# A change to a kernel

A Trainium2 kernel in raw Bass. Each change is traced through the code before it is run; then its result is given, and at the end why.

## The inputs

From the reference program:

~~~python
kernel_name = 'mk_seq_postln_d1_jaxref_r8_57fcf7'
~~~

The reference program's inputs, by name, type and shape:

~~~text
L0_attn_x: float32 [8, 1024, 128]
L0_attn_W_up: float32 [128, 512]
L0_attn_conv_w: float32 [4, 256]
L0_attn_conv_b: float32 [256]
L0_attn_Wq: float32 [64, 4, 4]
L0_attn_Wk: float32 [64, 4, 4]
L0_attn_Wv: float32 [64, 4, 4]
L0_attn_W_ig: float32 [768, 4]
L0_attn_b_ig: float32 [4]
L0_attn_W_fg: float32 [768, 4]
L0_attn_b_fg: float32 [4]
L0_attn_norm_w: float32 [256]
L0_attn_skip: float32 [256]
L0_attn_W_down: float32 [256, 128]
L0_ffn_gate_w: float32 [16, 128]
L0_ffn_ws_in: float32 [128, 128]
L0_ffn_vs_in: float32 [128, 128]
L0_ffn_ws_out: float32 [128, 128]
L0_ffn_e_win: float32 [16, 128, 64]
L0_ffn_e_vin: float32 [16, 128, 64]
L0_ffn_e_wout: float32 [16, 64, 128]
~~~

## The kernel

This version passes the check below. Parts that the changes do not touch are left out, as marked.

~~~python
from contextlib import ExitStack
import concourse.bass as bass
from concourse import mybir
F32 = mybir.dt.float32
F32R = mybir.dt.float32r
BF16 = mybir.dt.bfloat16
ALU = mybir.AluOpType
ACT = mybir.ActivationFunctionType
AX = mybir.AxisListType
P = 128
EPS_MIX = 1e-6
EPS_LN = 1e-5
NEG = -1e30
def mixer_moe_block(nc, x, W_up, conv_w, conv_b, Wq, Wk, Wv, W_ig, b_ig, W_fg, b_fg, norm_w, skip,
                    W_down, gate_w, ws_in, vs_in, ws_out, e_win, e_vin, e_wout, out):
    B, S, E = x.shape
    INNER = W_up.shape[1] // 2
# ... lines 18 to 23 left out
    NX, _, HX = e_win.shape
    NJ = NX * HX // P
    TOPK = 4
    G = 512
    NC = G // P
    HALVES = S // G
    NG = B * HALVES
    CS = S // P
    R = B * NH
    QD = Wq.shape[1]
    EARLY = B // 2
    LATE = HALVES * (B - EARLY)
    assert E == P and INNER == 2 * P and DH == 64 and NH == 4 and HX == 64 and HALVES == 2
    x_g = x.rearrange("b (f k p) e -> (b f) p k e", f=HALVES, p=P)
    out_g = out.rearrange("b (f k p) e -> (b f) p k e", f=HALVES, p=P)
# ... lines 39 to 44 stand in the diff
        def sb(name, shape, dt=F32):
            return ctx.enter_context(nc.sbuf_tensor(name, shape, dt))
        def sem(name):
            return ctx.enter_context(nc.semaphore(name))
        def sems(name, *counts):
            if not counts:
                return sem(name)
            return [sems(f"{name}_{i}", *counts[1:]) for i in range(counts[0])]
        bank = [ctx.enter_context(nc.psum_tensor(f"bank{i}", [P, 512], F32)) for i in range(8)]
        ident = sb("ident", [P, P])
        block_mask = sb("block_mask", [P, P])
        center = sb("center", [P, P])
        pair_rows = sb("pair_rows", [P, NJ, P], F32R)
# ... lines 58 to 63 left out
        gate_rows = sb("gate_rows", [NX, P])
        w_gate = sb("w_gate", [P, NX])
        w_down = sb("w_down", [P, NP, E])
        in_hi = sb("in_hi", [P, 2, NJ + 1, P], F32R)
        in_lo = sb("in_lo", [P, 2, NJ + 1, P], F32R)
        ewout = sb("ewout", [P, NJ, E])
# ... lines 70 to 97 left out
        xa = sb("xa", [P, NP, G])
        silu_z = sb("silu_z", [P, NP, G])
        xT2 = sb("xT2", [P, G])
        keyT = sb("keyT", [P, NP, G])
        vals = sb("vals", [P, NC, NH, DV])
        max_b = sb("max_b", [P, NH, G])
        D = sb("D", [P, 2, 2, 2, NP, P])
        C = sb("C", [P, 2, 2, NP, P])
        inter_w = sb("inter_w", [P, NP, G])
        keys = sb("keys", [P, 2, INNER])
        qs = sb("qs", [P, NP, G])
# ... lines 109 to 140 left out
        mixed = sb("mixed", [P, NP, G])
        y1 = sb("y1", [P, NC, E])
        st1 = sb("st1", [P, NC, 6])
        mv1 = sb("mv1", [P, NC, 2])
        ve1 = sb("ve1", [P, NC])
        rs1 = sb("rs1", [P, NC])
# ... lines 147 to 152 stand in the diff
        w_up = sb1("w_up", [P, 2 * INNER])
        qkv_block = sb1("qkv_block", [P, 3, NP, P])
        rows = sb1("rows", [8, INNER])
        v_center = sb1("v_center", [P, NP, P])
# ... lines 157 to 159 left out
        x_hi = sb1("x_hi", [P, HALVES, G], F32R)
        x_lo = sb1("x_lo", [P, HALVES, G], F32R)
        x_in = sb1("x_in", [P, HALVES, NC, E])
        x_t = sb1("x_t", [P, HALVES, G])
        xm = sb1("xm", [P, HALVES, NP, HALO + G])
        acc = sb1("acc", [P, HALVES, NP, G])
        xact = sb1("xact", [P, HALVES, 2 * NP, G])
        in_w = sb1("in_w", [P, 2, NJ + 1, P])
        pair_f = sb1("pair_f", [P, NJ, P])
        p1.close()
        yT = sb("yT", [P, G])
        yT_hi = sb("yT_hi", [P, G], F32R)
        yT_lo = sb("yT_lo", [P, G], F32R)
        ge = sb("ge", [P, NC, NX])
        ge1 = sb("ge1", [P, NC, NX])
        top = sb("top", [P, NC, 8])
        rest = sb("rest", [P, NC, NX + TOPK])
# ... lines 177 to 184 stand in the diff
        z2 = sb("z2", [P, NC, E])
        st2 = sb("st2", [P, NC, 6])
        mv2 = sb("mv2", [P, NC, 2])
        ve2 = sb("ve2", [P, NC])
        rs2 = sb("rs2", [P, NC])
        out_sb = sb("out_sb", [P, NC, E])
        x_loaded = sems("x_loaded", HALVES)
        xt_mm = sems("xt_mm", HALVES)
        xt_out = sems("xt_out", HALVES)
        x_lo_done = sems("x_lo_done", HALVES)
        up_mm = sems("up_mm", HALVES)
        up_out = sems("up_out", HALVES)
        halo_done = sem("halo_done")
        late_tap_done = sems("late_tap_done", HALVES)
        tap_done = sems("tap_done", HALVES)
        xact_done = sems("xact_done", HALVES)
        xact_stored = sems("xact_stored", HALVES)
        xt_stored = sems("xt_stored", HALVES)
        gate_x_mm = sems("gate_x_mm", HALVES)
        gate_mm = sems("gate_mm", HALVES)
# ... lines 205 to 223 left out
        key_mm, key_out = sems("key_mm", NP), sems("key_out", NP)
        val_mm, val_out = sems("val_mm", 2), sems("val_out", 2)
        qs_done = sem("qs_done")
        skip_done = sem("skip_done")
        score_mm, C_done = sems("score_mm", 2, 2), sems("C_done", 2, 2)
        keytok_mm, keytok_out = sems("keytok_mm", 2), sems("keytok_out", 2)
        u_mm, u_out = sems("u_mm", NC), sems("u_out", NC)
        upd_mm, kept_done, state_done = sems("upd_mm", NC), sems("kept_done", NC), sems("state_done", NC)
        sq_done, ssq_done = sem("sq_done"), sem("ssq_done")
        nrm_done = sems("nrm_done", 4)
        rh_done = sem("rh_done")
        hn_done = sem("hn_done")
        hnT_mm, mixed_done, hs_done = sems("hnT_mm", NP), sems("mixed_done", NP), sems("hs_done", NP)
# ... lines 237 to 241 left out
        yT_hi_done, yT_lo_done = sem("yT_hi_done"), sem("yT_lo_done")
        logit_mm, ge_done = sem("logit_mm"), sem("ge_done")
        route = sem("route")
        combT_mm, combT_out = sem("combT_mm"), sem("combT_out")
# ... lines 246 to 251 stand in the diff
        out_done = sem("out_done")
        def nth(g, per, i):
            return g * per + i + 1
        def alone(eng):
            eng.sem_inc(waited, 1)
        def groups(eng, mix, ffn, ready):
            for g in range(SCAN_GROUPS):
                mix(g, g - 1 if g else None, g % HALVES)
            ready()
            with eng.Fori(SCAN_GROUPS, NG - 2, HALVES) as g:
                mix(g, g - 1, 1)
                mix(g + 1, g, 0)
            mix(NG - 1, NG - 2, 1)
            ffn(NG - 1)
# ... lines 266 to 270 left out
        def taps_by(b, n):
            if isinstance(b, int) and b >= EARLY:
# ... lines 273 to 278 left out
        def prev(eng, s, g, per=1):
            if isinstance(g, int) and g == 0:
                return
            eng.wait_ge(s, g * per)
# ... lines 283 to 285 left out
        def _(sp):
# ... lines 287 to 292 left out
            load(rows[0:TAPS, :], conv_w, vec_in)
            for i, v in ((VB, conv_b), (VN, norm_w), (VS, skip), (VS + 1, skip)):
                load(rows[i:i + 1, :], v.rearrange("(a n) -> a n", a=1), vec_in)
# ... lines 296 to 302 left out
            load(b_i[:], b_ig.rearrange("(h a) -> h a", a=1).partition_broadcast(NC * B), mixer_w_in)
            load(b_f[:], b_fg.rearrange("(h a) -> h a", a=1).partition_broadcast(NC * B), mixer_w_in)
            load(w_down[:], W_down.rearrange("(s p) e -> p s e", p=P), mixer_w_in)
            assert n[0] == MIXER_DMAS, n[0]
            ffn_loads = [(ewout[:], e_wout.rearrange("(j t) h d -> (t h) j d", t=P // HX)), (wsout[:], ws_out)]
            for m, (w, w_shared) in enumerate(((e_win, ws_in), (e_vin, vs_in))):
                ffn_loads += [(in_w[:, m, 1:].rearrange("p j (t h) -> p (j t) h", h=HX), w.rearrange("e d h -> d e h")),
# ... lines 310 to 314 left out
            def phase1(b):
                first, last = isinstance(b, int) and b == 0, isinstance(b, int) and b == B - 1
                for f in range(HALVES):
                    if not last:
                        sp.wait_ge(xt_mm[f], b + 1)
                        sp.dma_start(x_in[:, f], x_g[HALVES * b + HALVES + f]).then_inc(x_loaded[f], 16)
                    if isinstance(b, int) and HALVES * b + f < FFN_DMAS:
# ... lines 322 to 349 left out
            def load_max(g):
                sp.dma_start(max_b[:], max_d[g].rearrange("h t -> (h t)").partition_broadcast(P)).then_inc(max_in, 16)
            def load_inter(g):
                for par in range(2):
                    sp.dma_start(inter_w[par * DH:(par + 1) * DH],
                                 inter_d[g].rearrange("(p two) t -> two p t", two=2)[par].partition_broadcast(DH)
                                 ).then_inc(inter_in, 16)
            def load_xa(g):
                sp.dma_start(xa[:], xact_d[g].rearrange("p (s t) -> p s t", t=G)[:, 0:NP]).then_inc(xa_in, 16)
            def load_z(g):
                sp.dma_start(silu_z[:], xact_d[g].rearrange("p (s t) -> p s t", t=G)[:, NP:]).then_inc(z_in, 16)
            def store_rows(dram, rows, s, f, part):
                by_chunk = dram.rearrange("(b f) h (k t) -> f k b h t", f=HALVES, k=NC)
                n = R // 2
                for k in range(NC):
                    r = k * R + part * n
                    sp.dma_start(by_chunk[f, k, batches(part)], rows[r:r + n, f]).then_inc(s, 16)
# ... lines 367 to 371 left out
            def load_decay(part):
                sp.wait_ge(decay_stored, 16 * (part + 1))
                c = slice(part * EARLY * CS, (part + 1) * EARLY * CS)
                for par in range(2):
                    for p in range(NP):
                        sp.dma_start(decay[par * DH:(par + 1) * DH, p, c],
                                     decay_d[2 * p + par, batches(part)].rearrange("b c -> (b c)").partition_broadcast(DH)
# ... lines 379 to 404 left out
            def mix(g, f, part):
                first = isinstance(g, int) and g == 0
                if isinstance(g, int) and g == 1:
# ... lines 408 to 410 left out
                sp.wait_ge(arg_sub, nth(g, 4, 3))
                if not (isinstance(g, int) and g == NG - 1):
# ... lines 413 to 421 left out
                    elif isinstance(g, int) and g == 2:
                        store_decay(1)
                        store_maxima(1, 0)
                        store_maxima(1, 1)
                        load_decay(1)
# ... lines 427 to 432 stand in the diff
                    for p in range(NP):
                        sp.wait_ge(hs_done[p], g + 1)
# ... lines 435 to 440 stand in the diff
                    sp.wait_ge(y1_done, g + 1)
# ... lines 442 to 454 stand in the diff
            pool.memset(ident[:], 0.0).then_inc(pool_const, 1)
            pool.memset(block_mask[:], 1.0).then_inc(pool_const, 1)
            pool.memset(center[:], -1.0 / DH).then_inc(pool_const, 1)
            pool.memset(pair_f[:], 0.0).then_inc(pool_const, 1)
# ... lines 459 to 461 left out
            pool.affine_select(out=ident[:], in_=ident[:], compare_op=ALU.not_equal, fill=1.0, base=0,
# ... lines 463 to 473 left out
            pool.tensor_tensor(center[:], center[:], ident[:], ALU.add).then_inc(pool_const, 1)
# ... lines 475 to 477 left out
            for m in range(3):
                for s in range(NP):
                    i = pool.tensor_tensor(qkv_block[:, m, s].rearrange("p (b d) -> p b d", d=QD), mask,
                                           qkv_small[:, m, s].unsqueeze(1).to_broadcast([P, P // QD, QD]), ALU.mult)
            i.then_inc(blocks_made, 1)
            halves = pair_f[:].rearrange("r j (t m) -> r j t m", t=P // HX)
            for part in range(2):
                pool.affine_select(out=halves, in_=halves, compare_op=ALU.not_equal, fill=1.0, base=-NX * part,
                                   pattern=[[-2, NJ], [-1, 2], [0, HX]], channel_multiplier=1).then_inc(pool_const, 1)
# ... lines 487 to 491 left out
            for m in range(2):
                pool.wait_ge(in_split, 1 + m)
                pool.tensor_tensor(in_lo[:, m], in_w[:, m], in_hi[:, m].bitcast(F32), ALU.subtract).then_inc(in_split, 1)
            pool.memset(vals[:, :, :, DH:DV], 1.0).then_inc(phase2_const, 1)
            masked = pool.to_reg(NEG)
            def args(g, kp):
# ... lines 498 to 500 left out
                for par in range(2):
                    prev(pool, C_done[kp][par], g)
                    pool.tensor_tensor(
                        D[:, kp, par],
                        a_g.rearrange("p k (s two) -> p two k s", two=2)[:, par, 2 * kp:2 * kp + 2]
                        .unsqueeze(3).to_broadcast([P, 2, NP, P]),
                        max_b[:].rearrange("p (s two) (k t) -> p two k s t", two=2, k=NC)[:, par, 2 * kp:2 * kp + 2],
                        ALU.subtract).then_inc(arg_sub, 1)
                for par in range(2):
                    pool.wait_ge(arg_sub, nth(g, 4, 2 * kp + par))
                    alone(pool)
# ... lines 512 to 516 left out
            def weigh_queries(g):
                pool.wait_ge(xa_in, 16 * (g + 1))
                pool.wait_ge(inter_in, 32 * (g + 1))
                prev(pool, u_mm[NC - 1], g)
                pool.tensor_tensor(qs[:], xa[:], inter_w[:], ALU.mult).then_inc(qs_done, 1)
            def mix(g, f, part):
                dec = decay[:].rearrange("p s (g k) -> p g k s", k=NC)[:, bass.ds(g, 1)].rearrange("p g k s -> p (g k) s")
                for k in range(NC):
                    if k:
                        pool.wait_ge(state_done[k - 1], g + 1)
                    else:
                        prev(pool, state_done[NC - 1], g)
                    if (part, k) in ((0, 0), (1, NC - 1)):
                        pool.sem_inc(kept_done[k], 1)
                    else:
                        pool.tensor_tensor(kept[:], state[:], dec[:, k, :].unsqueeze(2).to_broadcast([P, NP, 2 * DV]),
                                           ALU.mult).then_inc(kept_done[k], 1)
                    if k == 0:
                        prev(pool, down_mm, g)
                        alone(pool)
                    if k < NP:
                        pool.tensor_scalar(mixed[:, k], xa[:, k], vecs[:, k, VS:VS + 1], None, ALU.mult
                                           ).then_inc(skip_done, 1)
                    if k in (2, 3) and not (isinstance(g, int) and g == NG - 1):
                        args(g + 1, k - 2)
                for kp in range(2):
                    c = slice(2 * kp, 2 * kp + 2)
                    pool.wait_ge(nrm_done[3], nth(g, 2, kp))
                    pool.tensor_tensor(r_h[:, c].rearrange("p k h -> p (k h)"), var_h[:, c].rearrange("p k h -> p (k h)"),
                                       half[:, 0:2 * NH], ALU.pow).then_inc(rh_done, 1)
                    pool.wait_ge(rh_done, nth(g, 2, kp))
                    pool.tensor_tensor(hn[:, c].rearrange("p k (h d) -> p (k h) d", d=DH),
                                       u_sb[:, c].rearrange("p k h d -> p (k h) d")[:, :, 0:DH],
                                       r_h[:, c].rearrange("p k h -> p (k h)").unsqueeze(2).to_broadcast([P, 2 * NH, DH]),
                                       ALU.mult).then_inc(hn_done, 1)
                if not (isinstance(g, int) and g == NG - 1):
# ... lines 553 to 555 left out
                if f is not None:
# ... lines 557 to 565 left out
            pool.memset(gext[:, :, NX:NX + TOPK], -1.0).then_inc(phase2_const, 1)
            pool.memset(half[:], -0.5).then_inc(phase2_const, 1)
            pool.memset(combT[:].bitcast(F32), 0.0).then_inc(phase2_const, 1)
            pool.wait_ge(decay_in, 16 * 2 * NP)
            pool.wait_ge(phase2_const, 5)
            def ready():
# ... lines 572 to 575 left out
        def _(act):
            def copy(dst, src):
                return act.activation(dst, src, ACT.Copy)
# ... lines 579 to 586 left out
            def phase1_xt(b, f, n=0):
# ... lines 588 to 593 left out
                copy(x_t[:, f], bank[n][:]).then_inc(xt_out[f], 1)
            def phase1(b):
                first = isinstance(b, int) and b == 0
                for f in range(HALVES):
# ... lines 598 to 601 left out
                    for p in range(NP):
                        act.wait_ge(up_mm[f], b * 2 * NP + p + 1)
                        copy(xm[:, f, p, HALO:], bank[1 + p][:]).then_inc(up_out[f], 1)
# ... lines 605 to 618 left out
                    if f == 0:
                        act.wait_ge(up_out[0], b * 2 * NP + NP)
                        copy(xm[:, 1, :, 0:HALO], xm[:, 0, :, G:G + HALO]).then_inc(halo_done, 1)
# ... lines 622 to 626 left out
            def fold_parts():
                act.wait_ge(fold1_mm, 1)
                act.activation(w_key[:].rearrange("p s d -> p (s d)"), bank[5][:, 0:INNER], ACT.Copy, scale=DH ** -0.5)
                copy(v_center[:].rearrange("p s d -> p (s d)"), bank[5][:, INNER:])
                copy(w_up_t[:].rearrange("p s d -> p (s d)"), bank[6][:, 0:INNER])
                n8, small = 2 * NH * NP, bank[6][:, INNER:]
                copy(g_pad[:, 0:NP, :, R - NH:R], small[:, 0:n8].rearrange("p (s t h) -> p s t h", s=NP, t=2))
                copy(g_v[:].rearrange("p s d -> p (s d)"), small[:, n8:2 * n8])
                copy(w_gate[:], small[:, 2 * n8:2 * n8 + NX]).then_inc(fold1_out, 1)
            def fold_products():
                act.wait_ge(fold2_mm, 1)
                copy(w_val[:], bank[7][:, 0:INNER])
                copy(g_pad[:, NP, :, R - NH:R],
                     bank[7][:, INNER:INNER + 2 * NH].rearrange("p (t h) -> p t h", t=2)).then_inc(weights_ready, 1)
            def mix_front(g):
                for p in range(NP):
                    act.wait_ge(key_mm[p], g + 1)
                    prev(act, keytok_mm[1], g)
                    copy(keyT[:, p], bank[1 + p][:]).then_inc(key_out[p], 1)
                act.wait_ge(val_mm[0], g + 1)
                copy(vals[:, 0:2, :, 0:DH].rearrange("p k h d -> p (k h) d"),
                     bank[3][:].rearrange("p (q d) -> p q d", d=DH)).then_inc(val_out[0], 1)
            def decays(g):
                for q in range(4):
                    act.wait_ge(arg_masked, nth(g, 4, q))
# ... lines 652 to 680 left out
            def mix(g, f, part):
                first, second = (isinstance(g, int) and g == i for i in range(2))
                if isinstance(f, int) and f == 0:
# ... lines 684 to 686 left out
                if f is not None:
                    ffn_head(f)
                for j in range(NJ + 1):
                    if f is not None:
# ... lines 691 to 693 left out
                    if j in U_SLOT:
# ... lines 695 to 698 left out
                        if k == 0:
                            prev(act, hn_done, g, 2)
                        copy(u_sb[:, k].rearrange("p h d -> p (h d)"), bank[3][:, 0:NH * DV]).then_inc(u_out[k], 1)
                        if k % 2:
                            c = slice(k - 1, k + 1)
                            act.wait_ge(u_out[k], g + 1)
                            if k == 1:
                                prev(act, ssq_done, g, 2)
                            else:
                                act.wait_ge(ssq_done, nth(g, 2, 0))
# ... lines 709 to 711 left out
                last = isinstance(g, int) and g == NG - 1
# ... lines 713 to 716 left out
                if not last:
                    decays(g + 1)
                if not last:
                    mix_front(g + 1)
            def ffn_head(f):
                act.wait_ge(yT_mm, f + 1)
                prev2(act, z2_done, f)
                copy(yT[:], bank[7][:]).then_inc(yT_out, 1)
                copy(yT_hi[:], bank[7][:]).then_inc(yT_hi_done, 1)
                if isinstance(f, int) and f == 0:
                    scan_logs(1)
                act.wait_ge(logit_mm, f + 1)
                act.activation(ge[:].rearrange("p k e -> p (k e)"), bank[6][:, 0:NC * NX], ACT.Exp,
                               scale=-1.0).then_inc(ge_done, 1)
# ... lines 731 to 738 stand in the diff
                act.activation(s_in[:, j % 2], bank[4][:], ACT.Silu).then_inc(silu_done, 1)
            def ffn(f):
                ffn_head(f)
                for j in range(NJ + 1):
                    ffn_slot(f, j)
            def late_xm(h):
                b, f = late_half(h)
                act.wait_ge(tap_done[f], taps_by(b, 0))
                for p in range(NP):
                    act.wait_ge(up_mm[f], b * 2 * NP + p + 1)
                    copy(xm[:, f, p, HALO:], bank[LATE_UP[p]][:]).then_inc(up_out[f], 1)
# ... lines 750 to 752 left out
                for p in range(NP):
                    act.wait_ge(up_out[f], b * 2 * NP + p + 1)
                    act.activation(acc[:, f, p], xm[:, f, p, 0:G], ACT.Identity, bias=vecs[:, p, VB:VB + 1],
# ... lines 756 to 758 left out
            def late_xact(h):
                b, f = late_half(h)
                phase1_xact(*late_half(h - 1))
                if f == 0 and h < LATE:
                    act.wait_ge(up_out[0], b * 2 * NP + NP)
                    copy(xm[:, 1, :, 0:HALO], xm[:, 0, :, G:G + HALO]).then_inc(halo_done, 1)
# ... lines 765 to 782 left out
            def scan_ends(s):
                act.wait_ge(ends_mm, s + 1)
                copy(end_rows[:].rearrange("r k t f -> r (k t f)"), ends_bank(s)[0:R, 0:NC * 2 * HALVES]).then_inc(act_scan, 1)
# ... lines 786 to 816 left out
            for h in (2, 3):
                copy(max_b[:, h], bank[(1, 2, 3, 0)[h]][:]).then_inc(max_in, 4)
# ... lines 819 to 821 left out
            copy(inter_w[:, 0], bank[3][:]).then_inc(inter_in, 16)
# ... lines 823 to 827 left out
            groups(act, mix, ffn, lambda: None)
        @block.vector
        def _(dve):
# ... lines 831 to 833 left out
            dve.tensor_tensor(up_lo[:], w_up[:], up_hi[:].bitcast(F32), ALU.subtract).then_inc(up_split, 1)
# ... lines 835 to 837 left out
            def x_low(b, f):
                dve.wait_ge(xt_out[f], b + 1)
                dve.tensor_tensor(x_lo[:, f], x_t[:, f], x_hi[:, f].bitcast(F32), ALU.subtract
# ... lines 841 to 891 left out
            def scan_chunks(s):
# ... lines 893 to 899 left out
                dve.tensor_tensor(flat_rows(rows_a), flat_rows(pre_i), flat_rows(lfc), ALU.subtract).then_inc(dve_scan, 1)
# ... lines 901 to 907 left out
            def scan_carry(s):
# ... lines 909 to 923 left out
                dve.tensor_tensor(rows_decay[:], carry_rows[:, 0:CS], end_max[:], ALU.subtract).then_inc(dve_scan, 1)
            def scan_maxima(s):
# ... lines 926 to 936 left out
                dve.tensor_scalar(neg_end[:], last_max, -1.0, None, ALU.mult).then_inc(dve_scan, 1)
                dve.tensor_tensor(flat_rows(rows_floor), flat_rows(lfc), flat_rows(run_max), ALU.add).then_inc(dve_scan, 1)
            def back(s, n):
                dve.wait_ge(back_mm, 2 * BACK if s else n + 1)
                d = (a_tok, w_tok, floor_tok)[n][:].rearrange("p b f k h -> p f k b h")
                rows = back_bank(s, n)[:, 0:CS * R].rearrange("p (f k b h) -> p f k b h", f=HALVES, k=NC, b=B)
# ... lines 943 to 972 left out
            def weigh_scores(g, kp):
                for par in range(2):
                    dve.wait_ge(D_done, nth(g, 4, 2 * kp + par))
# ... lines 976 to 981 left out
            def weigh_keys(g, kp, part):
                dve.wait_ge(keytok_mm[kp], g + 1)
                n = 1 if kp and part else 2
                dve.tensor_tensor(keys[:, 0:n].rearrange("p k (h d) -> p (k h) d", d=DH),
                                  bank[0][:, 0:n * INNER].rearrange("p (q d) -> p q d", d=DH),
                                  of_group(w_tok, g)[:, 2 * kp:2 * kp + n, :].rearrange("p k h -> p (k h)")
                                  .unsqueeze(2).to_broadcast([P, n * NH, DH]), ALU.mult).then_inc(keytok_out[kp], 1)
# ... lines 989 to 1004 left out
            def head_scale(g, kp):
# ... lines 1006 to 1008 left out
                dve.scalar_tensor_tensor(nrm[:, c], total, -1.0, total, ALU.mult, ALU.max).then_inc(nrm_done[0], 1)
# ... lines 1010 to 1013 left out
                dve.scalar_tensor_tensor(nrm2[:, c], nrm1[:, c], EPS_MIX, nrm1[:, c], ALU.mult, ALU.mult
# ... lines 1015 to 1020 left out
                dve.scalar_tensor_tensor(var_h[:, c], ssq[:, c], 1.0 / DH, nrm2[:, c], ALU.mult, ALU.add
                                         ).then_inc(nrm_done[3], 1)
            def gate_heads(g):
                dve.wait_ge(skip_done, nth(g, NP, NP - 1))
                dve.wait_ge(z_in, 16 * (g + 1))
                for p in range(NP):
                    dve.wait_ge(hnT_mm[p], g + 1)
                    dve.scalar_tensor_tensor(mixed[:, p], bank[1 + p][:], vecs[:, p, VN:VN + 1], mixed[:, p],
                                             ALU.mult, ALU.add).then_inc(mixed_done[p], 1)
                for p in range(NP):
                    dve.wait_ge(mixed_done[p], g + 1)
                    dve.tensor_tensor(mixed[:, p], mixed[:, p], silu_z[:, p], ALU.mult
                                      ).then_inc(hs_done[p], 1)
            flat = lambda t: t[:].rearrange("p k e -> p (k e)")
            def statistics(g, src, st, mv, ve, st_s, mv_s, ve_s):
# ... lines 1036 to 1039 left out
                alone(dve)
# ... lines 1041 to 1045 left out
            def normalise(dst, src, mv, rs, s):
                for k in range(NC):
                    i = dve.tensor_scalar(dst[:, k], src[:, k], mv[:, k, 0:1], rs[:, k:k + 1], ALU.subtract, ALU.mult)
# ... lines 1049 to 1071 left out
            def mix(g, f, part):
                first = isinstance(g, int) and g == 0
# ... lines 1074 to 1076 left out
                if f is not None:
                    routing(f, 0)
                for j in range(NJ + 2):
                    if f is not None:
                        ffn_slot(f, j)
                    if isinstance(g, int):
                        scan_steps(g, j)
                    for what, arg in DVE_SLOT.get(j, ()):
                        if first:
                            late(LATE_STEPS.get((what, arg), 0))
                        if what == "route":
                            if f is not None:
                                routing(f, arg)
                        else:
                            {"C": weigh_scores, "K": lambda g, kp: weigh_keys(g, kp, part),
                             "S": lambda g, k: update_state(g, k, part), "R": head_scale}[what](g, arg) \
                                if arg is not None else gate_heads(g)
# ... lines 1094 to 1099 left out
                if f is not None:
                    ffn_sum(f)
                mixer_norm(g)
                if not (isinstance(g, int) and g == NG - 1):
                    mix_front(g + 1)
                yT_low(g)
                if f is not None:
                    ffn_norm(f)
# ... lines 1108 to 1113 stand in the diff
                if part == 0:
                    dve.wait_ge(ge_done, f + 1)
                    dve.tensor_scalar(ge1[:], ge[:], 1.0, None, ALU.add).then_inc(route, 1)
                    after(1)
                    dve.reciprocal(gext[:, :, 0:NX], ge1[:]).then_inc(route, 1)
                elif part == 1:
                    after(2)
                    alone(dve)
                    for k in range(NC):
                        i = dve.max(top[:, k], gext[:, k])
                    i.then_inc(route, 1)
                    after(3)
                    dve.memset(top[:, :, TOPK:8], -1.0).then_inc(route, 1)
                    after(4)
                    alone(dve)
                    for k in range(NC):
                        i = dve.match_replace(rest[:, k], top[:, k], gext[:, k], 0.0)
                    i.then_inc(route, 1)
                elif part == 2:
                    after(5)
                    dve.tensor_tensor(chosen[:], gext[:, :, 0:NX], rest[:, :, 0:NX], ALU.subtract).then_inc(route, 1)
                    after(6)
                    dve.tensor_reduce(csum[:], chosen[:], AX.X, ALU.add).then_inc(route, 1)
# ... lines 1137 to 1149 stand in the diff
                    dve.wait_ge(silu_done, nth(f, NJ + 1, j))
                    dve.wait_ge(vin_mm, nth(f, NJ + 1, j))
                    if j >= 3:
                        dve.wait_ge(h2_done, nth(f, NJ, j - 3))
                    dst = h2 if j == 0 else h1
# ... lines 1155 to 1162 stand in the diff
                dve.wait_ge(z2_done, f + 2)
                statistics(f, z2, st2, mv2, ve2, st2_done, mv2_done, ve2_done)
            def ffn_norm(f):
                dve.wait_ge(rs2_done, f + 1)
                prev(dve, out_stored, f, 16)
                normalise(out_sb, z2, mv2, rs2, out_done)
            def ffn(f):
                routing(f, 0)
                for j in range(NJ + 2):
# ... lines 1172 to 1181 left out
            groups(dve, mix, ffn, lambda: None)
        @block.tensor
        def _(pe):
            pe.wait_ge(pool_const, IDENT)
            def fold_parts():
# ... lines 1187 to 1189 left out
                for s in range(NP):
# ... lines 1191 to 1194 left out
                    pe.transpose(bank[6][:, c], w_up[:, c], ident[:])
# ... lines 1196 to 1199 left out
                pe.transpose(small[:, 2 * n8:2 * n8 + NX], gate_rows[:], ident[0:NX, 0:NX]).then_inc(fold1_mm, 1)
# ... lines 1201 to 1224 left out
            def phase1_xt(b, f, n=0):
# ... lines 1226 to 1228 left out
                elif not (isinstance(b, int) and b == 0):
                    pe.wait_ge(xt_out[1], b)
                for k in range(NC):
                    i = pe.transpose(bank[n][:, k * P:(k + 1) * P], x_in[:, f, k], ident[:])
                i.then_inc(xt_mm[f], 1)
            def phase1_up(b, f, q):
                if f:
                    pe.wait_ge(up_out[0], b * 2 * NP + q + 1)
                elif not (isinstance(b, int) and b == 0):
# ... lines 1238 to 1348 left out
            def key_tokens(g, kp, part):
                pe.wait_ge(state_done[1] if kp else val_out[1], g + 1)
                for k in range(1 if kp and part else 2):
                    for p in range(NP):
                        i = pe.transpose(bank[0][:, k * INNER + p * P:k * INNER + (p + 1) * P],
                                         keyT[:, p, (2 * kp + k) * P:(2 * kp + k + 1) * P], ident[:])
                i.then_inc(keytok_mm[kp], 1)
            def chunk(g, k, part):
                kp, kk = k // 2, k % 2
                pe.wait_ge(u_out[k - 1] if k else val_out[0], g + 1)
                if k == 0:
                    if isinstance(g, int) and g == 0:
# ... lines 1361 to 1363 left out
                    prev(pe, state_done[NC - 1], g)
# ... lines 1365 to 1386 left out
            def head_transposes(g):
                pe.wait_ge(hn_done, nth(g, 2, 1))
                if isinstance(g, int) and g == 2:
                    pe.wait_ge(back_out, 2 * BACK)
                for p in range(NP):
                    pe.wait_ge(C_done[1][p], g + 1)
                    for k in range(NC):
                        i = pe.transpose(bank[1 + p][:, k * P:(k + 1) * P], hn[:, k, p * P:(p + 1) * P], ident[:])
# ... lines 1395 to 1406 left out
            def ffn_head(f):
                pe.wait_ge(Y_done, f + 1)
                prev2(pe, z2_done, f)
                for k in range(NC):
                    i = pe.transpose(bank[7][:, k * P:(k + 1) * P], Y[:, k], ident[:])
                i.then_inc(yT_mm, 1)
            def ffn_logits(f):
                pe.wait_ge(yT_out, f + 1)
                for k in range(NC):
                    i = pe.matmul(bank[6][:, k * NX:(k + 1) * NX], yT[:, k * P:(k + 1) * P], w_gate[:], start=True, stop=True)
                i.then_inc(logit_mm, 1)
            def ffn_in(f, j):
                for m, (done, free) in enumerate(((hin_mm, silu_done), (vin_mm, h1_done))):
                    if j:
                        pe.wait_ge(free, nth(f, NJ + 1, j - 1))
# ... lines 1422 to 1425 left out
                    pe.matmul(o, in_lo[:, m, j], yT_hi[:], start=False, stop=False)
                    if j == 0 and m == 0:
                        pe.wait_ge(yT_lo_done, f + 1)
                    pe.matmul(o, in_hi[:, m, j], yT_lo[:], start=False, stop=True).then_inc(done, 1)
# ... lines 1430 to 1437 stand in the diff
                    pe.wait_ge(h2_done, nth(f, NJ, j - 2))
                else:
                    pe.wait_ge(combT_out, f + 1)
                pe.matmul(bank[6][:], pair_rows[:, j - 1], combT[:], start=True, stop=True).then_inc(bc_mm, 1)
            def ffn_out(f, j):
                if j:
                    pe.wait_ge(h2_done, nth(f, NJ, j - 1))
                else:
                    pe.wait_ge(h1_done, nth(f, NJ + 1, 0))
                w = ewout[:, j - 1] if j else wsout[:]
                for k in range(NC):
                    i = pe.matmul(bank[7][:, k * P:(k + 1) * P], h2[:, j % 2, k * P:(k + 1) * P], w,
                                  start=(j == k == 0), stop=(j == NJ), skip_group_check=True)
                if j == NJ:
                    i.then_inc(o_mm, 1)
            def ffn_slot(f, j):
                if j == 2:
# ... lines 1455 to 1461 stand in the diff
            def late_steps(what, arg):
                if (what, arg) == ("C", 0):
                    late_first(4)
                elif (what, arg) == ("K", 1):
# ... lines 1466 to 1483 left out
            def mix(g, f, part):
                first = isinstance(g, int) and g == 0
                if f is not None:
# ... lines 1487 to 1493 left out
                if f is not None:
                    ffn_logits(f)
                for j in range(NJ + 3):
                    if isinstance(g, int):
                        scan_steps(g, j)
                    if f is not None:
                        ffn_slot(f, j)
                    for what, arg in PE_SLOT.get(j, ()):
                        {"S": scores, "K": lambda g, kp: key_tokens(g, kp, part),
                         "C": lambda g, k: chunk(g, k, part), "D": down}[what](g, arg) \
                            if arg is not None else head_transposes(g)
                        if first:
                            late_steps(what, arg)
                if not (isinstance(g, int) and g == NG - 1):
                    mix_front(g + 1)
            def stay_warm(f, n):
                pe.wait_ge(silu_done, (f + 1) * (NJ + 1))
                for i in range(n):
                    pe.matmul(bank[4][:], in_hi[:, 0, 0], yT_hi[:], start=True, stop=True)
            def ffn(f):
# ... lines 1514 to 1516 left out
                for j in range(NJ + 3):
                    ffn_slot(f, j)
            def back(s, n):
                pe.wait_ge(act_scan, s * ACT_SCAN + SCAN_INTER + 1 + n) if n else pe.wait_ge(dve_scan, s * DVE_SCAN + 6)
                for f in range(HALVES):
                    i = pe.transpose(back_bank(s, n)[:, f * P:(f + 1) * P], (rows_a, rows_w, rows_floor)[n][:, f], ident[:])
                i.then_inc(back_mm, 1)
            def scan_ends(s):
                pe.wait_ge(dve_scan, s * DVE_SCAN + 6)
                for k in range(NC):
                    i = pe.matmul(ends_bank(s)[0:R, k * 2 * HALVES:(k + 1) * 2 * HALVES], ident[:, k * R:(k + 1) * R],
                                  ends[:].rearrange("p t f -> p (t f)"), start=(k == 0), stop=True, skip_group_check=True)
                i.then_inc(ends_mm, 1)
            def scan_carry(s):
# ... lines 1531 to 1533 left out
                for k in range(NC):
                    i = pe.matmul(ends_bank(s)[k * R:(k + 1) * R, NC * 2 * HALVES:NC * 2 * HALVES + HALVES],
                                  ident[0:R, 0:R], carried[:, k], start=True, stop=True, skip_group_check=True)
# ... lines 1537 to 1557 left out
            for h in range(NH):
                if h == NH - 1:
                    pe.wait_ge(back_out, 1)
                for k in range(NC):
                    i = pe.matmul(bank[(1, 2, 3, 0)[h]][:, k * P:(k + 1) * P],
                                  ident[:, k * R + h:k * R + h + 1].to_broadcast([P, P]), run_max[:, 0],
# ... lines 1564 to 1570 left out
            for p in range(NP):
                for k in range(NC):
                    for par in range(2):
                        r = k * R + 2 * p + par
                        i = pe.matmul(bank[(3, 0)[p]][par * DH:(par + 1) * DH, k * P:(k + 1) * P],
                                      ident[:, r:r + 1].to_broadcast([P, DH]), rows_inter[:, 0],
# ... lines 1577 to 1587 left out
            groups(pe, mix, ffn, lambda: None)
PE_SLOT = {0: (("C", 0),), 1: (("C", 1), ("S", 1), ("K", 1)), 2: (("C", 2),), 3: (("C", 3),),
           6: (("H", None),), 8: (("D", 0),), 9: (("D", 1),)}
DVE_SLOT = {0: (("route", 1), ("S", 0), ("route", 2)), 1: (("S", 1), ("route", 3), ("C", 1), ("K", 1)), 2: (("S", 2), ("R", 0)),
# ... lines 1592 to 1599 left out
SCAN_DECAY = 10
SCAN_MAX = 12
DVE_SCAN = 14
SCAN_DECAY_EXP = 5
SCAN_INTER = 7
# ... lines 1605 to 1610 stand in the diff
        'L0_attn_W_down', 'L0_ffn_gate_w', 'L0_ffn_ws_in', 'L0_ffn_vs_in', 'L0_ffn_ws_out', 'L0_ffn_e_win',
        'L0_ffn_e_vin', 'L0_ffn_e_wout']
_OUTS = [((8, 1024, 128), 'float32')]
def kernel(**inputs):
# ... lines 1615 to 1620 left out
    for name in _INS:
        a = _np.ascontiguousarray(inputs[name])
        arrays[f"in_{name}_dram"] = a
        args.append(nc.dram_tensor(f"in_{name}_dram", a.shape, _mybir.dt.from_np(a.dtype), kind="ExternalInput").ap())
    for i, (shape, dtype) in enumerate(_OUTS):
        dt = _mybir.dt.from_np(_np.dtype(dtype))
        args.append(nc.dram_tensor(f"out_{i}_dram", shape, dt, kind="ExternalOutput").ap())
# ... lines 1628 to 1630 left out
~~~

## The check

Each version is built for the chip and then run in the instruction-level simulator with its race detector on. The run must end, and the outputs must be finite and agree with the reference within bounds. A version can fail by a data race, a semaphore race, a deadlock, NaN or inf, wrong values, a read of memory that it has not written, or a refusal by the build. The simulator fills memory that was never written with NaN and refuses most reads of bytes that still belong to an earlier tile.

## Change 1, to the kernel above

~~~diff
--- before.py
+++ after.py
@@ -39,6 +39,7 @@
     xact_d = nc.dram_tensor("xact_scratch", [NG, P, 2 * NP * G], F32).ap()
     xt_d = nc.dram_tensor("xt_scratch", [NG, P, G], F32).ap()
     max_d = nc.dram_tensor("max_scratch", [NG, NH, G], F32).ap()
+    weight_d = nc.dram_tensor("weight_scratch", [NG, NX - NX_MM, G], F32).ap()
     inter_d = nc.dram_tensor("inter_scratch", [NG, NH, G], F32).ap()
     decay_d = nc.dram_tensor("decay_scratch", [NH, B, CS], F32).ap()
     with ExitStack() as ctx:
@@ -147,6 +148,7 @@
         Y = sb("Y", [P, NC, E])
         gext = sb("gext", [P, NC, NX + TOPK])
         combT = sb("combT", [P, G], F32R)
+        full_rows = sb("full_rows", [3 * NX, G])
         p1 = ExitStack()
         def sb1(name, shape, dt=F32):
             return p1.enter_context(nc.sbuf_tensor(name, shape, dt))
@@ -177,8 +179,8 @@
         chosen = sb("chosen", [P, NC, NX])
         csum = sb("csum", [P, NC])
         crec = sb("crec", [P, NC])
-        comb = sb("comb", [P, NC, NX])
-        comb2 = sb("comb2", [P, NC, 2 * NX], F32R)
+        comb3 = sb("comb3", [P, NC, 3 * NX])
+        row_b = sb("row_b", [P, 2, (NX - NX_MM) // 4, G])
         s_in = sb("s_in", [P, 2, G])
         h1 = sb("h1", [P, 2, G])
         h2 = sb("h2", [P, 2, G])
@@ -246,6 +248,7 @@
         hin_mm, vin_mm = sem("hin_mm"), sem("vin_mm")
         silu_done, h1_done = sem("silu_done"), sem("h1_done")
         bc_mm, h2_done = sem("bc_mm"), sem("h2_done")
+        weight_stored, row_in = sem("weight_stored"), sems("row_in", 2)
         o_mm = sem("o_mm")
         z2_done, st2_done, mv2_done, ve2_done = sem("z2_done"), sem("st2_done"), sem("mv2_done"), sem("ve2_done")
         rs2_done = sem("rs2_done")
@@ -427,6 +430,8 @@
                     sp.wait_ge(skip_done, nth(g, NP, NP - 1))
                     sp.wait_ge(score_mm[1][1], g + 1)
                     load_xa(g + 1)
+                    if f is not None:
+                        weight_rows(f)
                     if first:
                         late(5)
                         late(6)
@@ -435,6 +440,8 @@
                     load_z(g + 1)
                     if first:
                         late(7)
+                if isinstance(g, int) and g == NG - 1:
+                    weight_rows(f)
                 if f is not None:
                     store(f)
                 if not (isinstance(g, int) and g == NG - 1):
@@ -442,13 +449,28 @@
                     sp.dma_start(x_res[:], x_g[g + 1]).then_inc(x_res_in, 16)
                 if first:
                     late_xact(LATE)
+            def weight_rows(f):
+                sp.wait_ge(combT_out, f + 1)
+                alone(sp)
+                sp.dma_start(weight_d[f], full_rows[2 * NX + NX_MM:]).then_inc(weight_stored, 16)
+                prev(sp, h2_done, f, NJ)
+                alone(sp)
+                sp.wait_ge(weight_stored, 16 * (f + 1))
+                alone(sp)
+                for i in range(2):
+                    for t in range(2):
+                        rows = weight_d[f].rearrange("(i n t) x -> i t n x", i=2, t=2)[i, t]
+                        sp.dma_start(row_b[t * HX:(t + 1) * HX, i], rows.partition_broadcast(HX)).then_inc(row_in[i], 16)
+            def last(f):
+                weight_rows(f)
+                store(f)
             def store(f):
                 sp.wait_ge(out_done, f + 1)
                 sp.dma_start(out_g[f], out_sb[:]).then_inc(out_stored, 16)
             def ready():
                 sp.wait_ge(max_stored, 32 * HALVES * NC)
                 sp.wait_ge(rows_stored, 32 * HALVES * NC)
-            groups(sp, mix, store, ready)
+            groups(sp, mix, last, ready)
             sp.wait_ge(out_stored, 16 * NG)
         @block.gpsimd
         def _(pool):
@@ -731,8 +753,10 @@
             def ffn_slot(f, j):
                 if j == 2:
                     act.wait_ge(combT_mm, f + 1)
-                    prev(act, bc_mm, f, NJ)
-                    copy(combT[0:2 * NX], bank[6][0:2 * NX, :]).then_inc(combT_out, 1)
+                    prev(act, bc_mm, f, NJ_MM)
+                    prev(act, weight_stored, f, 16)
+                    copy(combT[0:2 * NX], bank[6][0:2 * NX, :])
+                    copy(full_rows[2 * NX:], bank[6][2 * NX:3 * NX, :]).then_inc(combT_out, 1)
                 act.wait_ge(hin_mm, nth(f, NJ + 1, j))
                 if j >= 2:
                     act.wait_ge(h1_done, nth(f, NJ + 1, j - 2))
@@ -1108,6 +1132,7 @@
             def yT_low(f):
                 dve.wait_ge(yT_hi_done, f + 1)
                 dve.tensor_tensor(yT_lo[:], bank[7][:], yT_hi[:].bitcast(F32), ALU.subtract).then_inc(yT_lo_done, 1)
+            comb, comb2 = comb3[:, :, 2 * NX:], comb3[:, :, 0:2 * NX].bitcast(F32R)
             def routing(f, part):
                 def after(n):
                     dve.wait_ge(route, f * ROUTE + n)
@@ -1137,13 +1162,13 @@
                     after(7)
                     dve.reciprocal(crec[:], csum[:]).then_inc(route, 1)
                     after(8)
-                    dve.tensor_tensor(comb[:], chosen[:], crec[:].unsqueeze(2).to_broadcast([P, NC, NX]), ALU.mult
+                    dve.tensor_tensor(comb, chosen[:], crec[:].unsqueeze(2).to_broadcast([P, NC, NX]), ALU.mult
                                       ).then_inc(route, 1)
                 else:
                     after(9)
-                    dve.tensor_copy(comb2[:, :, 0:NX], comb[:]).then_inc(route, 1)
+                    dve.tensor_copy(comb2[:, :, 0:NX], comb).then_inc(route, 1)
                     after(10)
-                    dve.tensor_tensor(comb2[:, :, NX:], comb[:], comb2[:, :, 0:NX].bitcast(F32), ALU.subtract
+                    dve.tensor_tensor(comb2[:, :, NX:], comb, comb2[:, :, 0:NX].bitcast(F32), ALU.subtract
                                       ).then_inc(route, 1)
             def ffn_slot(f, j):
                 if j <= NJ:
@@ -1155,8 +1180,14 @@
                     dve.tensor_tensor(dst[:, j % 2], s_in[:, j % 2], bank[5][:], ALU.mult).then_inc(h1_done, 1)
                 if j >= 2:
                     dve.wait_ge(h1_done, nth(f, NJ + 1, j - 1))
-                    dve.wait_ge(bc_mm, nth(f, NJ, j - 2))
-                    dve.tensor_tensor(h2[:, (j - 1) % 2], h1[:, (j - 1) % 2], bank[6][:], ALU.mult).then_inc(h2_done, 1)
+                    if j - 1 <= NJ_MM:
+                        dve.wait_ge(bc_mm, nth(f, NJ_MM, j - 2))
+                        row = bank[6][:]
+                    else:
+                        i, n = divmod(j - 2 - NJ_MM, 2)
+                        dve.wait_ge(row_in[i], 32 * (f + 1))
+                        row = row_b[:, i, n]
+                    dve.tensor_tensor(h2[:, (j - 1) % 2], h1[:, (j - 1) % 2], row, ALU.mult).then_inc(h2_done, 1)
             def ffn_sum(f):
                 dve.wait_ge(o_mm, f + 1)
                 dve.tensor_tensor(flat(z2), bank[7][:], flat(Y), ALU.add).then_inc(z2_done, 1)
@@ -1430,8 +1461,9 @@
             def combine_transposes(f):
                 pe.wait_ge(route, (f + 1) * ROUTE)
                 pe.wait_ge(ge_done, f + 1)
+                alone(pe)
                 for k in range(NC):
-                    i = pe.transpose(bank[6][0:2 * NX, k * P:(k + 1) * P], comb2[:, k].bitcast(F32), ident[:])
+                    i = pe.transpose(bank[6][0:3 * NX, k * P:(k + 1) * P], comb3[:, k], ident[:])
                 i.then_inc(combT_mm, 1)
             def combine_rows(f, j):
                 if j > 1:
@@ -1455,7 +1487,7 @@
                     combine_transposes(f)
                 if j <= NJ:
                     ffn_in(f, j)
-                if 2 <= j <= NJ + 1:
+                if 2 <= j <= NJ_MM + 1:
                     combine_rows(f, j - 1)
                 if j >= 2:
                     ffn_out(f, j - 2)
@@ -1605,6 +1637,8 @@
 ACT_SCAN = 10
 BACK = 3
 ROUTE = 11
+NJ_MM = 4
+NX_MM = 8
 WARM = 20
 _INS = ['L0_attn_x', 'L0_attn_W_up', 'L0_attn_conv_w', 'L0_attn_conv_b', 'L0_attn_Wq', 'L0_attn_Wk', 'L0_attn_Wv',
         'L0_attn_W_ig', 'L0_attn_b_ig', 'L0_attn_W_fg', 'L0_attn_b_fg', 'L0_attn_norm_w', 'L0_attn_skip',
~~~

### Trace

1. Hunks in order, no judgement.
   - DRAM `weight_d` is added as `[NG, NX - NX_MM, G]`, and SBUF `full_rows` as `[3*NX, G]`.
   - `comb`/`comb2` become slices of `comb3 [P, NC, 3*NX]`; `row_b [P, 2, (NX-NX_MM)//4, G]` is new.
   - Semaphores `weight_stored` and `row_in[0..1]` are new.
   - SP gains `weight_rows` in `mix` and `last`, moving `full_rows` to `weight_d` to `row_b`.
   - ACT slot 2: `bc_mm` counts by `NJ_MM`, a `weight_stored` wait is added, and there are two copies out of bank 6.
   - DVE: routing writes into `comb3`; `ffn_slot` uses bank 6 only for `j - 1 <= NJ_MM` and `row_b` after that.
   - PE: the transposes cover `3*NX` rows, and `combine_rows` runs only for `2 <= j <= NJ_MM + 1`.
   - Constants are `NJ_MM = 4` and `NX_MM = 8`.

2. Sizes. `NJ = NX * HX // P = NX/2`. `PE_SLOT` reaches slot 9 within a `NJ + 3` loop, which suits `NX = 16`, `NJ = 8`. Then `full_rows` is 48 rows, `weight_d[f]` is 8 x 512, and `row_b` is 2 x 2 x 512 floats (8 KiB per partition). `full_rows[2*NX + NX_MM:]` is rows 40..47, which is 8 rows and matches `weight_d[f]`. The SBUF total cannot be formed from the printed lines.

3. Do the broadcast rows match the experts? Blocks J = 5..8 use experts 2(J-1) and 2(J-1)+1, since `e_win` is loaded as `(j t)`. At j=6, `divmod(0, 2)` = (0,0), and row `(i n t)` = t gives experts 8 and 9. At j=7, (0,1) gives 10 and 11. At j=8, (1,0) gives 12 and 13. At j=9, (1,1) gives 14 and 15. The partition half `t * HX` matches. Values are right.

4. Operand legality. The transpose of `comb3[:, k]` is [128, 48] into `bank[6][0:48]`, four times 128 columns, one bank. The ACT copies start at partitions 0 and 32. ACT may read PSUM; the DMA touches only SBUF and DRAM. Row 40 as a start is a DMA source only. All 48 columns have writers before `route` reaches 11: `comb` at part 2, both `comb2` halves at part 3. This holds.

5. `combT`/`full_rows` lifetimes. Only the second ACT copy increments `combT_out`; ACT is strict FIFO by the Trainium skill's engine queue description, and the older code orders groups of copies the same way (`fold1_out`). `combT` is overwritten after `bc_mm >= 4f`, which is all four matmuls per group. `full_rows` is overwritten after `weight_stored >= 16f`, the full count. Closed by `prev(act, weight_stored, f, 16)`.

6. SP chain for f=0, 1, last. SP waits `combT_out >= f+1`, stores, waits `h2_done >= 8f` (nothing at f=0), then `weight_stored >= 16(f+1)`, then issues four loads. Each `row_in[i]` gains 32 per group, and DVE waits for 32(f+1). The next group's loads come after `h2_done >= 8(f+1)`, after DVE has met both waits and finished reading `row_b`. No partial counts mix between groups. Each `weight_d[f]` read follows the full count of its write, as the Trainium skill's DMA page asks.

7. Could SP deadlock? In `mix`, `weight_rows(f)` follows the waits on `skip_done` and `score_mm[1][1]`; the latter is PE slot 1. `combT_out` comes at ACT slot 2 and DVE needs `row_in[0]` at slot 6, while `hs_done` is waited for later on SP. The last group calls `weight_rows(NG-2)` in `mix` and `weight_rows(NG-1)` in `last`. No cycle is visible.

8. Bank 6. `combine_rows(1)` waits `combT_out`; rows 2..4 wait for the earlier `h2_done`. The next `ffn_logits` follows `ffn_out(f, 8)`, which waited `h2_done` 8(f+1). Bank 6 is safe. `comb3` is rewritten by DVE only after it has met `bc_mm` of the same group, which follows the transposes on PE.

9. What did the removed `bc_mm` waits for blocks 5..8 also order? DVE slot j writes `h2[:, (j - 1) % 2]`, a buffer last holding block j-3. PE reads block j-3 in `ffn_out(f, j-3)`, in its slot j-1. The old wait was for `combine_rows(f, j-1)` in PE slot j, issued after that read, and matmuls complete in program order per the Trainium skill's TensorE page. So the old wait also freed the h2 buffer. Is there a substitute now?

10. Slots 6, 7, 8: DVE first waits `vin_mm` at `nth(f, NJ + 1, j)`, from `ffn_in(f, j)` in PE slot j, after `ffn_out(f, j-3)`. For j=8: block 7 writes h2[1]; block 5 was read by `ffn_out(5)` in slot 7, before `ffn_in(8)`. Covered.

11. Slot 9 (`j = NJ + 1`): the `if j <= NJ` part is skipped, so there is no `vin_mm` wait. DVE waits only `h1_done` for block 8, its own semaphore, and `row_in[1] >= 32(f+1)`. It then writes `h2[:, 0]`. PE reads `h2[:, 0]` for block 6 in `ffn_out(f, 6)`, in slot 8, issued after `ffn_in(f, 8)`. The latest PE event known to DVE is `vin_mm` of `ffn_in(8)`, which precedes those four matmuls. `silu_done` goes back only to `hin_mm` of block 8. `row_in[1]` goes back to `combT_out` and the previous group's `h2_done`. None follows `ffn_out(6)`.

12. Could a mixer wait between DVE slots 8 and 9 cover it? Part of `DVE_SLOT` is left out, so the mixed groups are not settled. The closing `ffn(NG - 1)` runs its own `for j in range(NJ + 2)` loop without mixer parts. Part of that body is left out, but printed `ffn_slot` and the routing waits (`route`, `ge_done`) name no PE event after `ffn_out(6)`. The write and the read of h2[0] stand unordered there.

13. Weighing. Row mapping, DMA counts, bank 6 and `full_rows` close. The remaining fault is the write-after-read on `h2[:, 0]` between DVE slot 9 and PE `ffn_out(f, 6)`; a detector that goes by ordering should report it even if timing usually favours PE. Space is an open minor risk. The forecast is a data race.

Verdict before the run: it fails with a data race (chance of passing: 12 in 100).

### Result

The version failed with a data race.

~~~text
RaceCondition: Single-core race (core 0)
WRITE(h2) without proper synchronization with prior op READ(h2) which is PE instruction #950, but this WRITE is only synchronized with PE instructions through #949.
Prior Instruction I-4847 :  PE Matmult wait:S[h2_done]>=6 out=[dt.float32@bank7_set:[[512, 128], [1, 128]]] in=[dt.float32@ewout_set+640:[[1024, 128], [1, 128]], dt.float32@h2_set:[[1024, 128], [1, 128]]] start_tensor_calc=False stop_tensor_calc=False tile_size=(128, 128) tile_position=(0, 0) 
Current Instruction I-2449 : DVE TensorTensor wait:S[row_in_1]>=32 out=[dt.float32@h2_set:[[1024, 128], [1, 512]]] in=[dt.float32@h1_set:[[1024, 128], [1, 512]], dt.float32@row_b_set+1536:[[2048, 128], [1, 512]]] op=AluOpType.mult  update:S[h2_done]++1
~~~

## Trying a fix

Step 11 found this fault. The message's PE Matmult, #950, waits `h2_done` >= 6 and takes `ewout` at 640: `ffn_out(0, 6)`. The write waits `row_in_1` >= 32 and reads `row_b` at 1536, so it is slot 9; PE is known only through #949. `ffn_out(f, NJ - 2)` needs its own signal.

~~~diff
--- before.py
+++ after.py
@@ -250,4 +250,5 @@
         bc_mm, h2_done = sem("bc_mm"), sem("h2_done")
         weight_stored, row_in = sem("weight_stored"), sems("row_in", 2)
+        h2_read = sem("h2_read")
         o_mm = sem("o_mm")
         z2_done, st2_done, mv2_done, ve2_done = sem("z2_done"), sem("st2_done"), sem("mv2_done"), sem("ve2_done")
@@ -1186,4 +1187,6 @@
                     else:
                         i, n = divmod(j - 2 - NJ_MM, 2)
+                        if j == NJ + 1:
+                            dve.wait_ge(h2_read, f + 1)
                         dve.wait_ge(row_in[i], 32 * (f + 1))
                         row = row_b[:, i, n]
@@ -1483,4 +1486,6 @@
                 if j == NJ:
                     i.then_inc(o_mm, 1)
+                elif j == NJ - 2:
+                    i.then_inc(h2_read, 1)
             def ffn_slot(f, j):
                 if j == 2:
~~~

The last of the four matmuls of `ffn_out(f, 6)` now raises `h2_read` once per group, and DVE slot 9 waits for f + 1, so all reads of `h2[:, 0]` precede the write. The old kernel waited there for a later PE event, `combine_rows(f, 8)`, so no new cycle arises. The count fits the loop and the closing group. One more semaphore is a small risk; a later fault hidden by the stop in group 0 is the larger one. Chance of passing: 86 in 100.

The patched version passed the check.

The run confirms that the added order satisfies the check; the patched version was not run on a chip. The patch cures the fault: slot 9 waits for `ffn_out(f, NJ - 2)`, the last reader of that half before the write, and slots 6 to 8 get no new wait. It keeps the whole change and gives up one semaphore and the freedom to write before that read. No other printed place needs mending.

## Why change 1 failed

The rule comes from the message and the Trainium skill's overview: engines run independently, and unsynchronised access to the same memory is a real hazard. A wait that brings in data may also free the buffer about to be written. Before the change, the `bc_mm` wait for block 8 did both.

On hardware the outcome is untested. PE issues the read immediately after `ffn_in(f, 8)`, while DVE has further multiplies first, so timing likely favours PE.

The trace in hindsight. The forecast was right. Step 9 found the second job of the removed `bc_mm` wait, and steps 10 and 11 decided the case by separating slots 6 to 8 from slot 9. Step 2 inferred `NX = 16`, `NJ = 8`; the message's strides 2048 for `row_b` and 1024 for `ewout` confirm both. Step 12 left the mixed groups open because part of `DVE_SLOT` is left out. The message settles that doubt: `row_in_1>=32` is group 0, which `groups` passes as f to a mixed call, so nothing covers it there either. The space doubt is settled too, since the build went through. The patched version passed, so the first fault hid no second one that the check can see.

To carry over. When a change removes or replaces a semaphore wait, list every buffer reuse the old wait also ordered, and test separately each loop trip where a guarded block with other waits is skipped.
